# A change to a kernel

A Trainium2 kernel in raw Bass. Each change is traced through the code before it is run; then its result is given, and at the end why.

## The inputs

From the reference program:

~~~python
kernel_name = 'mk_prb_d1_jaxref_r8_12df89'
_drawn_inputs = setup_inputs
def setup_inputs(seed: int=0):
    np.random.seed(seed)
    _w = jnp.asarray
    def _L0_attn_setup():
        import jax, jax.numpy as jnp
        import numpy as np
        B, T, C = (64, 32, 128)
        N_HEAD, HEAD_SIZE, KV_RANK = (16, 64, 128)
        BLOCK_SIZE = 32
        key = jax.random.key(seed)
        ks = jax.random.split(key, 5)
        HD = N_HEAD * HEAD_SIZE
        def init(k, shape):
            fan_in = shape[0]
            bound = 1.0 / np.sqrt(fan_in)
            return jax.random.uniform(k, shape, jnp.float32, -bound, bound)
        return {'x': jax.random.normal(ks[0], (B, T, C), jnp.float32), 'w_kv_down': init(ks[1], (C, KV_RANK)), 'w_kv_up': init(ks[2], (KV_RANK, 2 * HD)), 'w_q': init(ks[3], (C, HD)), 'w_out': init(ks[4], (HD, C))}
    _L0_attn_in = _L0_attn_setup()
    def _L0_ffn_setup():
        import jax, jax.numpy as jnp
        import numpy as np
        B, T, D, E, H = (8, 256, 128, 8, 32)
        LN_EPS = 1e-05
        key = jax.random.key(seed)
        ks = jax.random.split(key, 4)
        return {'x': jax.random.normal(ks[0], (B, T, D), dtype=jnp.float32), 'Wg': jax.random.normal(ks[1], (E, D), dtype=jnp.float32) * 0.02, 'ln_scale': jnp.ones((E, D), dtype=jnp.float32), 'ln_bias': jnp.zeros((E, D), dtype=jnp.float32), 'W1': jax.random.normal(ks[2], (E, D, H), dtype=jnp.float32) * 0.02, 'b1': jnp.zeros((E, H), dtype=jnp.float32), 'W2': jax.random.normal(ks[3], (E, H, D), dtype=jnp.float32) * 0.02, 'b2': jnp.zeros((E, D), dtype=jnp.float32)}
    _L0_ffn_in = _L0_ffn_setup()
    _d = {'L0_attn_x': _L0_attn_in['x'], 'L0_attn_w_kv_down': _L0_attn_in['w_kv_down'], 'L0_attn_w_kv_up': _L0_attn_in['w_kv_up'], 'L0_attn_w_q': _L0_attn_in['w_q'], 'L0_attn_w_out': _L0_attn_in['w_out'], 'L0_ffn_Wg': _L0_ffn_in['Wg'], 'L0_ffn_ln_scale': _L0_ffn_in['ln_scale'], 'L0_ffn_ln_bias': _L0_ffn_in['ln_bias'], 'L0_ffn_W1': _L0_ffn_in['W1'], 'L0_ffn_b1': _L0_ffn_in['b1'], 'L0_ffn_W2': _L0_ffn_in['W2'], 'L0_ffn_b2': _L0_ffn_in['b2']}
    _x0 = _d['L0_attn_x']
    _d['L0_attn_x'] = jax.random.normal(jax.random.fold_in(jax.random.key(seed), 1), (4, 512, 128), dtype=_x0.dtype)
    del _x0
    return _d
def setup_inputs(seed=0):
    import zlib
    import numpy as np
    out = dict(_drawn_inputs(seed))
    spreads = {'L0_ffn_ln_scale': (1.0, 0.6),
     'L0_ffn_ln_bias': (0.0, 0.8),
     'L0_ffn_b1': (0.0, 0.8),
     'L0_ffn_b2': (0.0, 0.1)}
    factors = {'L0_attn_w_q': 8.0, 'L0_ffn_W1': 4.001, 'L0_ffn_W2': 3.646}
    for name, (base, spread) in spreads.items():
        noise = np.random.default_rng([zlib.crc32(name.encode()), seed]).standard_normal(out[name].shape)
        drawn = base * np.exp(spread * noise) if base else spread * noise
        out[name] = jnp.asarray(drawn.astype(out[name].dtype))
    for name, factor in factors.items():
        out[name] = (out[name] * factor).astype(out[name].dtype)
    return out
~~~

## The kernel

This version passes the check below. Parts that the changes do not touch are left out, as marked.

~~~python
import concourse.bass as bass
from concourse import mybir
from contextlib import ExitStack
F32 = mybir.dt.float32
F32R = mybir.dt.float32r
BF16 = mybir.dt.bfloat16
ALU = mybir.AluOpType
ACT = mybir.ActivationFunctionType
P = 128
NEG = -1.0e30
LN_EPS = 1e-5
def attention_and_experts(nc, x, w_kv_down, w_kv_up, w_q, w_out, wg, ln_scale, ln_bias, w1, b1, w2, b2, out):
    B, T, C = x.shape
    HD = w_q.shape[1]
    E, _, HID = w1.shape
    DH = 64
    PAIRS = HD // P
    TT = T // P
    NT = B * TT
    TOK = B * T
    G = E * HID // P
    EG = E // G
    UNITS = PAIRS * B
    SCALE = float(DH) ** -0.5
    assert C == P and T == 512 and w_kv_down.shape[1] == P and B == 4
    with ExitStack() as ctx:
        def sb(name, shape, dt=F32):
            return ctx.enter_context(nc.sbuf_tensor(name, shape, dt))
        def bank(name):
            return ctx.enter_context(nc.psum_tensor(name, [P, 512], F32))
        def sem(name):
# ... lines 32 to 54 stand in the diff
        cols8 = sb("cols8", [P, 3, E])
        b1_rows = sb("b1_rows", [G, P])
        bias_h = sb("bias_h", [P, G])
        ident = sb("ident", [P, P])
# ... lines 59 to 65 stand in the diff
        nrm = sb("nrm", [P, 4, NT])
        logit = sb("logit", [P, NT, E])
        pick = sb("pick", [P, NT, E])
        best = sb("best", [P, 2, NT])
        QSM = [[sb(f"QSM{i}{h}", [P, 2, 512], F32R) for h in range(2)] for i in range(2)]
        QS = [[q[:, 0, :] for q in row] for row in QSM]
        QM = [[q[:, 1, :] for q in row] for row in QSM]
        KD = [[sb(f"KD{i}{h}", [P, 512], F32R) for h in range(2)] for i in range(2)]
        KL = [[sb(f"KL{i}{h}", [P, 512], F32R) for h in range(2)] for i in range(2)]
        PR = [[sb(f"PR{i}{h}", [P, 1280]) for h in range(2)] for i in range(2)]
        PS = [[sb(f"PS{i}{h}", [P, 384]) for h in range(2)] for i in range(2)]
        VS = [sb(f"VS{i}", [P, 512]) for i in range(4)]
        DG = [sb(f"DG{h}", [P, TT, P], F32R) for h in range(2)]
        mx = [sb(f"mx{h}", [P, TT]) for h in range(2)]
        scratch = sb("scratch", [P, 512])
        rden = sb("rden", [P, 512])
# ... lines 82 to 88 stand in the diff
        by = bank("by")
        d_x = [sem(f"d_x{b}") for b in range(B)]
        d_wd = sem("d_wd")
        d_kv = sem("d_kv")
# ... lines 93 to 99 stand in the diff
        d_out = [sem(f"d_out{i}") for i in range(2)]
# ... lines 101 to 132 stand in the diff
        s_x, v_x = sem("s_x"), sem("v_x")
        v_turn = sem("v_turn")
        g_d, s_m, a_m = sem("g_d"), sem("s_m"), sem("a_m")
        s_st, a_e = sem("s_st"), sem("a_e")
        g_turn = sem("g_turn")
        g_s1 = sem("g_s1")
        g_s = sem("g_s")
# ... lines 140 to 157 stand in the diff
            sp.dma_start(rows8[:, 2, :], ln_bias).then_inc(d_small, 16)
            sp.dma_start(b1_rows[:], b1.rearrange("(g e) h -> g (e h)", g=G)).then_inc(d_small, 16)
# ... lines 160 to 172 stand in the diff
                sp.wait_ge(s_v, B * p)
                sp.dma_start(w_v[:].bitcast(F32), w_all[:, p, 4:6, :].bitcast(F32)).then_inc(d_wv, 16)
# ... lines 175 to 181 stand in the diff
                sp.wait_ge(v_o, b + 1)
                sp.dma_start(out_v[:, b * TT:(b + 1) * TT, :],
                             res[b % 2][:].rearrange("p (t c) -> p t c", c=C)).then_inc(d_out[b % 2], 16)
            for i in range(2):
                sp.wait_ge(d_out[i], 16 * B // 2)
        @block.gpsimd
        def _(pool):
            done = [0]
            def ordered(ins):
                done[0] += 1
                ins.then_inc(g_step, 1)
                pool.wait_ge(g_step, done[0])
            ordered(nc.gpsimd.memset(ident[:], 0.0))
            nc.gpsimd.affine_select(out=ident[:], in_=ident[:], compare_op=ALU.not_equal, fill=1.0, base=0,
                                    pattern=[[-1, P]], channel_multiplier=1).then_inc(g_const, 1)
# ... lines 197 to 207 stand in the diff
                last = nc.gpsimd.memset(order[:, e:e + 1], float(E - e))
            ordered(last)
            for i in range(2):
                ordered(nc.gpsimd.memset(KL[i][0][DH:P, :].bitcast(F32), -1.0 / DH))
                last = nc.gpsimd.memset(KL[i][1][0:DH, :].bitcast(F32), -1.0 / DH)
                if i == 0:
# ... lines 214 to 219 stand in the diff
                nc.gpsimd.tensor_tensor(DG[h][:], ident[:].unsqueeze(1).to_broadcast([P, TT, P]),
                                        mx[h][:].unsqueeze(2).to_broadcast([P, TT, P]),
                                        ALU.mult).then_inc(g_d, 1)
            def sums(u, i, h):
                pr, ps = PR[i][h], PS[i][h]
                pool.wait_ge(a_e, 3 * (2 * u + h + 1))
                pool.sem_inc(g_turn, 1)
                base = 4 * (2 * u + h)
                for blocks in (pr[:, 0:1024].rearrange("p (k c) -> p k c", k=2)[:, :, 0:P],
                               pr[:, 896:1152].rearrange("p (k c) -> p k c", k=2)):
                    nc.gpsimd.affine_select(out=blocks, in_=blocks, compare_op=ALU.is_ge, fill=0.0, base=0,
                                            pattern=[[0, 2], [1, P]], channel_multiplier=-1).then_inc(g_s1, 1)
                pool.wait_ge(g_s1, base + 2)
                nc.gpsimd.tensor_tensor(ps[:, 0:384], pr[:, 128:512], pr[:, 512:896], ALU.add).then_inc(g_s1, 1)
                pool.wait_ge(g_s1, base + 3)
                nc.gpsimd.tensor_tensor(ps[:, 128:384], ps[:, 128:384], pr[:, 1024:1280], ALU.add).then_inc(g_s1, 1)
                pool.wait_ge(g_s1, base + 4)
                nc.gpsimd.tensor_tensor(ps[:, 256:384], ps[:, 256:384], pr[:, 896:1024], ALU.add).then_inc(g_s, 1)
            def step(u, i, first=False, more=True):
                if not first:
# ... lines 240 to 244 left out
            step(-1, 1, first=True)
            for b in range(B):
                step(b, b % 2)
            with pool.Fori(1, PAIRS - 1) as p:
                for b in range(B):
                    step(B * p + b, b % 2)
            for b in range(B):
# ... lines 252 to 278 stand in the diff
                    last = nc.scalar.activation(QSM[i][h][own, :, :],
                                                bq[own, :].unsqueeze(1).to_broadcast([DH, 2, 512]), ACT.Copy)
                last.then_inc(a_q, 1)
            def high_keys(u, i):
                act.wait_ge(s_k, u + 1)
                nc.scalar.activation(KD[i][0][0:DH, :], bk[0:DH, :], ACT.Copy)
                nc.scalar.activation(KD[i][0][DH:P, :], bk[0:DH, :], ACT.Copy)
                nc.scalar.activation(KD[i][1][0:DH, :], bk[DH:P, :], ACT.Copy)
                nc.scalar.activation(KD[i][1][DH:P, :], bk[DH:P, :], ACT.Copy).then_inc(a_k, 1)
            def values(u, s):
                act.wait_ge(s_v, u + 1)
                nc.scalar.activation(VS[s][:], by[:], ACT.Copy).then_inc(a_v, 1)
            def max_rows(u, i, h):
                act.wait_ge(s_m, 2 * u + h + 1)
                rows = slice(DH, P) if h == 0 else slice(0, DH)
                nc.scalar.activation(QM[i][h][rows, :], (be, bd)[h][rows, :], ACT.Copy).then_inc(a_m, 1)
            def exps(u, i, h):
                for n, (src, c0, w) in enumerate(((st_a, 0, 512), (st_b, 512, 512), (st_c, 1024, 256))):
                    act.wait_ge(s_st, 3 * (2 * u + h) + n + 1)
                    nc.scalar.activation(PR[i][h][:, c0:c0 + w], src[:, 0:w], ACT.Exp).then_inc(a_e, 1)
            def reciprocal(u):
                act.wait_ge(s_l, u + 1)
                if not isinstance(u, int) or u > 0:
                    act.wait_ge(v_r2, u)
                nc.scalar.activation(rden[:], bk[:], ACT.Ln).then_inc(a_r, 1)
                act.wait_ge(a_r, 2 * u + 1)
                nc.scalar.activation(rden[:], rden[:], ACT.Exp, scale=-1.0).then_inc(a_r, 1)
            def step(u, b, first=False, prev=True, more=True, far=True):
                i = b % 2
                if not first:
                    exps(u, i, 0)
                if prev:
                    reciprocal(u - 1)
                if more:
                    values(u + 1, (b + 1) % 4)
                if not first:
                    exps(u, i, 1)
                if far:
                    high_parts(u + 2, i)
                    high_keys(u + 2, i)
# ... lines 319 to 329 stand in the diff
                    step(B * p + b, b)
# ... lines 331 to 336 stand in the diff
            def ordered(ins):
# ... lines 338 to 417 stand in the diff
                    own = slice(0, DH) if h == 0 else slice(DH, P)
                    other = slice(DH, P) if h == 0 else slice(0, DH)
                    last = nc.vector.tensor_tensor(QS[i][h][other, :], bq[own, :], QS[i][h][own, :].bitcast(F32),
                                            ALU.subtract)
                last.then_inc(v_q, 1)
            def low_keys(u, i):
                dve.wait_ge(a_k, u + 1)
                for h in range(2):
                    own = slice(0, DH) if h == 0 else slice(DH, P)
                    last = nc.vector.tensor_tensor(KL[i][h][own, :], bk[own, :], KD[i][h][own, :].bitcast(F32),
                                                   ALU.subtract)
                last.then_inc(v_k, 1)
            def maxima(u, h):
                base = 3 * (2 * u + h)
                for n, parts in enumerate((((bd, 0, 3),), ((be, 0, 2), (be, 384, 0)), ((bd, 0, 1),))):
                    dve.wait_ge(s_x, base + n + 1)
                    dve.sem_inc(v_turn, 1)
                    for src, c0, j in parts:
                        w = P * (j + 1)
                        last = nc.vector.tensor_tensor_reduce(
# ... lines 438 to 444 stand in the diff
                    dve.wait_ge(v_n, u)
                nc.vector.tensor_tensor(scratch[:], bk[:], rden[:], ALU.mult).then_inc(v_r, 1)
                dve.wait_ge(v_r, u + 1)
                nc.vector.scalar_tensor_tensor(out=scratch[:], in0=scratch[:], scalar=2.0, in1=rden[:],
                                               op0=ALU.subtract, op1=ALU.mult).then_inc(v_r2, 1)
            def normalise(u, p, b):
                dve.wait_ge(v_r2, u + 1)
                dve.wait_ge(s_y, u + 1)
                nc.vector.scalar_tensor_tensor(out=yT[:, p, b * T:(b + 1) * T], in0=by[:], scalar=-1.0,
                                               in1=scratch[:], op0=ALU.mult, op1=ALU.mult).then_inc(v_n, 1)
            def step(u, p, b, first=False, norm=True, more=True, far=True):
# ... lines 456 to 462 left out
                    low_parts(u + 2, i)
                    low_keys(u + 2, i)
                if norm:
                    normalise(u - 1, p if b else p - 1, (b - 1) % B)
# ... lines 467 to 547 stand in the diff
                    last = mm(bq[:], w_qk[:, w, :], xx[:, c], start=n == 0, stop=n == 2)
                last.then_inc(s_q, 1)
            def project_k(p, b):
                c = slice(b * T, (b + 1) * T)
                for n, (w, xx) in enumerate(((2, xh), (2, xl), (3, xh))):
                    last = mm(bk[:], w_qk[:, w, :], xx[:, c], start=n == 0, stop=n == 2)
                last.then_inc(s_k, 1)
            def project_v(b):
                for j in range(TT):
                    c = slice(b * T + j * P, b * T + (j + 1) * P)
                    for n, (xx, w) in enumerate(((xh, 0), (xh, 1), (xl, 0))):
                        last = mm(by[:, j * P:(j + 1) * P], xx[:, c], w_v[:, w, :], start=n == 0, stop=n == 2)
                last.then_inc(s_v, 1)
            def score_piece(i, h, dst, parts):
                for c0, j in parts:
                    w = T - P * j
                    k = slice(j * P, (j + 1) * P)
                    mm(dst[:, c0:c0 + w], KD[i][h][:, k], QS[i][h][:, T - w:T], start=True, stop=False)
                    last = mm(dst[:, c0:c0 + w], KL[i][h][:, k], QM[i][h][:, T - w:T], start=False, stop=True)
                last.then_inc(s_st, 1)
            def all_scores(u, i, h):
                pe.wait_ge(a_m, 2 * u + h + 1)
                for n, (dst, parts) in enumerate(((st_a, ((0, 0),)), (st_b, ((0, 1), (384, 3))), (st_c, ((0, 2),)))):
                    s = 3 * (2 * u + h) + n - 2
                    if not isinstance(s, int) or s > 0:
                        pe.wait_ge(a_e, s)
                    score_piece(i, h, dst, parts)
            def max_piece(i, h, dst, parts):
                for c0, j in parts:
                    w = P * (j + 1)
                    last = mm(dst[:, c0:c0 + w], QS[i][h][:, j * P:(j + 1) * P], KD[i][h][:, 0:w], start=True, stop=True)
                last.then_inc(s_x, 1)
            def pv(b, j):
                i, s = b % 2, b % 4
                w = T - P * j
                c0 = (0, 512, 1024, 896)[j]
                for h in range(2):
                    last = mm(by[h * DH:(h + 1) * DH, P * j:T], VS[s][:, j * P + h * DH:j * P + (h + 1) * DH],
                              PR[i][h][:, c0:c0 + w], start=j == 0, stop=j == TT - 1)
                if j == TT - 1:
                    last.then_inc(s_y, 1)
            def denominators(b):
                i = b % 2
                for h in range(2):
                    mm(bk[h * DH:(h + 1) * DH, 0:P], ones[:], PR[i][h][:, 0:P], start=True, stop=True)
                    last = mm(bk[h * DH:(h + 1) * DH, P:T], ones[:], PS[i][h][:], start=True, stop=True)
                last.then_inc(s_l, 1)
            def spread_max(h):
                mm((be, bd)[h][:], ones_r[:], DG[h][:].rearrange("p t c -> p (t c)"), start=True, stop=True).then_inc(s_m, 1)
            def step(u, p, b, first=False, prev=True, more=True, far=True):
# ... lines 598 to 603 left out
                if prev:
                    if far or more:
                        pe.wait_ge(v_k, u + 2)
                    else:
                        pe.wait_ge(v_r, u - 1)
                    pe.wait_ge(g_s, 2 * u)
                    denominators(pb)
# ... lines 611 to 615 left out
                if not first:
                    all_scores(u, i, 1)
                if more:
                    pe.wait_ge(v_q, u + 2)
                    pe.wait_ge(v_k, u + 2)
                    if not first:
                        pe.wait_ge(a_m, 2 * u + 2)
                    max_piece(1 - i, 0, bd, ((0, 3),))
                    max_piece(1 - i, 0, be, ((0, 2), (384, 0)))
# ... lines 625 to 628 left out
                if more:
                    pe.wait_ge(v_x, 6 * (u + 1) + 1)
                    max_piece(1 - i, 0, bd, ((0, 1),))
                if far:
                    if prev:
                        pe.wait_ge(v_r, u)
                    project_k(fp, fb)
                if more:
                    pe.wait_ge(v_x, 6 * (u + 1) + 3)
                    max_piece(1 - i, 1, bd, ((0, 3),))
                    max_piece(1 - i, 1, be, ((0, 2), (384, 0)))
                if prev:
# ... lines 641 to 644 left out
                    pe.wait_ge(g_s, 2 * u)
                    pv(pb, 0)
                if more:
                    pe.wait_ge(v_x, 6 * (u + 1) + 4)
# ... lines 649 to 654 stand in the diff
                    spread_max(0)
                if prev:
                    pv(pb, 2)
                    pv(pb, 3)
                if more:
# ... lines 660 to 669 stand in the diff
                for b in range(B):
# ... lines 671 to 694 stand in the diff
def kernel(**inputs):
    import numpy as _np
    import concourse.bacc as _bacc
# ... lines 698 to 701 left out
    for name in _INS:
        a = _np.ascontiguousarray(inputs[name])
        arrays[f"in_{name}_dram"] = a
        args.append(nc.dram_tensor(f"in_{name}_dram", a.shape, _mybir.dt.from_np(a.dtype), kind="ExternalInput").ap())
    shape = inputs["L0_attn_x"].shape
    dt = _mybir.dt.from_np(_np.dtype("float32"))
    args.append(nc.dram_tensor("out_0_dram", shape, dt, kind="ExternalOutput").ap())
# ... lines 709 to 711 left out
~~~

## The check

Each version is built for the chip and then run in the instruction-level simulator with its race detector on. The run must end, and the outputs must be finite and agree with the reference within bounds. A version can fail by a data race, a semaphore race, a deadlock, NaN or inf, wrong values, a read of memory that it has not written, or a refusal by the build. The simulator fills memory that was never written with NaN and refuses most reads of bytes that still belong to an earlier tile.

## Change 1, to the kernel above

~~~diff
--- before.py
+++ after.py
@@ -32,23 +32,20 @@
             return ctx.enter_context(nc.semaphore(name))
         yT = sb("yT", [P, PAIRS, TOK])
         xn = yT[:, 7, :].rearrange("p (t c) -> p t c", c=C)
-        xhat = yT[:, 6, :].rearrange("p (t c) -> p t c", c=C)
         xnT = yT[:, 5, :]
-        xhatT = yT[:, 4, :]
         kv_up = yT[:, 3, :]
         wq_raw = yT[:, 2, 0:HD]
-        w1_sb, w1s, w1b = (yT[:, 2, HD + n * E * HID:HD + (n + 1) * E * HID].rearrange("p (e h) -> p e h", e=E)
-                           for n in range(3))
+        w1_sb, w1b = (yT[:, 2, HD + n * E * HID:HD + (n + 1) * E * HID].rearrange("p (e h) -> p e h", e=E)
+                      for n in range(2))
         x_sb = yT[:, 1, :].rearrange("p (t c) -> p t c", c=C)
-        mask_new = yT[0:E, 0, :]
         wd, wdT = yT[:, 2, TOK - 2 * P:TOK - P], yT[:, 2, TOK - P:TOK]
         xh = sb("xh", [P, TOK], F32R)
         xl = sb("xl", [P, TOK], F32R)
         w_all = sb("w_all", [P, PAIRS, 6, P], F32R)
         w_qk = sb("w_qk", [P, 4, P], F32R)
         w_v = sb("w_v", [P, 2, P], F32R)
-        gT = sb("gT", [P, G, TOK])
-        mask_kept = nc.dram_tensor("mask_kept", [E, TOK], F32).ap()
+        xhat = sb("xhat", [P, NT, C])
+        w1s = sb("w1s", [P, E, HID])
         w2_sb = sb("w2_sb", [P, G, C])
         b2_sb = sb("b2_sb", [E, C])
         rows8 = sb("rows8", [E, 3, C])
@@ -59,7 +56,7 @@
         neg_qk = sb("neg_qk", [P, 512])
         ones = sb("ones", [P, DH])
         ones_r = sb("ones_r", [P, P], F32R)
-        expand = sb("expand", [E, E * HID])
+        expand = sb("expand", [E, E * HID], F32R)
         order = sb("order", [P, E])
         stats = sb("stats", [P, NT, 6])
         mv = sb("mv", [P, NT, 2])
@@ -82,7 +79,10 @@
         wout_sb = PR[0][1][:, 0:PAIRS * C].rearrange("p (r c) -> p r c", c=C)
         x_again = [PR[0][0][:, 0:512], PR[0][0][:, 512:1024], VS[2][:], VS[0][:]]
         res = [VS[1], scratch]
-        maskT = xl[0:E, :].bitcast(F32)
+        maskT = xl[0:E, :]
+        folded = w_all[:].bitcast(F32).rearrange("p r w c -> p (r w c)")
+        gT = folded[:, 0:G * TOK].rearrange("p (g t) -> p g t", g=G)
+        xhatT = folded[:, G * TOK:(G + 1) * TOK]
         st_a, st_b, st_c = bank("st_a"), bank("st_b"), bank("st_c")
         bd, be = bank("bd"), bank("be")
         bq, bk = bank("bq"), bank("bk")
@@ -93,7 +93,6 @@
         d_wq = sem("d_wq")
         d_small = sem("d_small")
         d_late = sem("d_late")
-        d_mask = sem("d_mask")
         d_xa = [sem(f"d_xa{b}") for b in range(B)]
         d_wqk = sem("d_wqk")
         d_wv = sem("d_wv")
@@ -101,32 +100,13 @@
         g_const = sem("g_const")
         g_step = sem("g_step")
         v_step = sem("v_step")
-        p_wdT = sem("p_wdT")
-        v_wdT = sem("v_wdT")
-        p_fold = sem("p_fold")
-        a_fold = sem("a_fold")
-        v_fold = sem("v_fold")
-        v_var = sem("v_var")
-        a_std = sem("a_std")
-        v_xn = sem("v_xn")
-        p_xnT = sem("p_xnT")
-        a_xnT = sem("a_xnT")
-        v_xnT = sem("v_xnT")
+        p_wdT, a_wdT = sem("p_wdT"), sem("a_wdT")
+        p_fold, a_fold, v_fold = sem("p_fold"), sem("a_fold"), sem("v_fold")
+        v_var, a_log, a_std = sem("v_var"), sem("a_log"), sem("a_std")
+        v_xn, p_xnT, a_xnT, v_xl = sem("v_xn"), sem("p_xnT"), sem("a_xnT"), sem("v_xl")
         v_xhat = sem("v_xhat")
-        p_xhatT = sem("p_xhatT")
-        v_xhatT = sem("v_xhatT")
-        p_rows = sem("p_rows")
-        v_cols = sem("v_cols")
-        p_bias = sem("p_bias")
-        v_bias = sem("v_bias")
-        p_logit = sem("p_logit")
-        v_mask = sem("v_mask")
-        p_hid = sem("p_hid")
-        a_hid = sem("a_hid")
-        p_maskT = sem("p_maskT")
-        v_maskT = sem("v_maskT")
-        p_exp = sem("p_exp")
-        v_gm = sem("v_gm")
+        p_rows, v_cols, g_w1 = sem("p_rows"), sem("v_cols"), sem("g_w1")
+        p_logit, v_logit, v_pick = sem("p_logit"), sem("v_logit"), sem("v_pick")
         s_q, s_k, s_v = sem("s_q"), sem("s_k"), sem("s_v")
         a_q, a_k, a_v = sem("a_q"), sem("a_k"), sem("a_v")
         v_q, v_k = sem("v_q"), sem("v_k")
@@ -140,18 +120,24 @@
         s_y, s_l = sem("s_y"), sem("s_l")
         a_r, v_r, v_r2 = sem("a_r"), sem("v_r"), sem("v_r2")
         v_n = sem("v_n")
+        p_xhatT, v_xhatT = sem("p_xhatT"), sem("v_xhatT")
+        p_maskT, v_maskT = sem("p_maskT"), sem("v_maskT")
+        p_hid, a_hid = sem("p_hid"), sem("a_hid")
+        p_exp, v_gm = sem("p_exp"), sem("v_gm")
         s_o, v_o = sem("s_o"), sem("v_o")
         x_v = x.rearrange("b (j p) c -> p (b j) c", p=P)
         out_v = out.rearrange("b (j p) c -> p (b j) c", p=P)
         block = ctx.enter_context(nc.Block())
-        tbank = [st_a, st_b, st_c, by]
-        mbank = [bd, be, bq, bk]
+        tbank = [by, st_a, st_b, st_c]
+        mbank = [bd, bq, be, bk]
+        FOLDS = ((2, 0), (4, 0), (2, 4), (4, 4))
+        hbank = [bd, be, bq]
+        ebank = [st_a, st_b]
+        obank = [st_c, bk]
         @block.sync
         def _(sp):
-            sp.dma_start(wd, w_kv_down).then_inc(d_wd, 16)
             for b in range(B):
                 sp.dma_start(x_sb[:, b * TT:(b + 1) * TT, :], x_v[:, b * TT:(b + 1) * TT, :]).then_inc(d_x[b], 16)
-            sp.dma_start(kv_up, w_kv_up).then_inc(d_kv, 16)
             sp.dma_start(wq_raw, w_q).then_inc(d_wq, 16)
             sp.dma_start(rows8[:, 0, :], wg).then_inc(d_small, 16)
             sp.dma_start(rows8[:, 1, :], ln_scale).then_inc(d_small, 16)
@@ -160,13 +146,10 @@
             sp.dma_start(w1_sb, w1.rearrange("e d h -> d e h")).then_inc(d_small, 16)
             sp.dma_start(w2_sb[:], w2.rearrange("(g e) h c -> (e h) g c", g=G)).then_inc(d_late, 16)
             sp.dma_start(b2_sb[:], b2).then_inc(d_late, 16)
-            sp.wait_ge(v_maskT, B)
-            sp.dma_start(mask_kept, mask_new).then_inc(d_mask, 16)
-            sp.wait_ge(a_fold, 5)
-            sp.wait_ge(v_fold, 5)
+            sp.wait_ge(v_fold, 3)
             sp.dma_start(w_qk[:].bitcast(F32), w_all[:, 0, 0:4, :].bitcast(F32)).then_inc(d_wqk, 16)
             sp.dma_start(w_v[:].bitcast(F32), w_all[:, 0, 4:6, :].bitcast(F32)).then_inc(d_wv, 16)
-            sp.wait_ge(d_mask, 16)
+            sp.wait_ge(v_fold, 5)
             with sp.Fori(1, PAIRS) as p:
                 sp.wait_ge(s_k, B * p)
                 sp.dma_start(w_qk[:].bitcast(F32), w_all[:, p, 0:4, :].bitcast(F32)).then_inc(d_wqk, 16)
@@ -175,7 +158,6 @@
             sp.wait_ge(s_l, UNITS - 1)
             sp.wait_ge(s_y, UNITS - 1)
             sp.dma_start(wout_sb, w_out.rearrange("(r p) c -> p r c", p=P)).then_inc(d_late, 16)
-            sp.dma_start(maskT, mask_kept).then_inc(d_late, 16)
             for b in range(B):
                 sp.dma_start(x_again[b].rearrange("p (t c) -> p t c", c=C), x_v[:, b * TT:(b + 1) * TT, :]).then_inc(d_xa[b], 16)
             for b in range(B):
@@ -197,11 +179,13 @@
             ordered(nc.gpsimd.memset(neg_qk[:], 0.0))
             nc.gpsimd.affine_select(out=neg_qk[:, 384:512], in_=neg_qk[:, 384:512], compare_op=ALU.is_ge,
                                     fill=NEG, base=0, pattern=[[-1, P]], channel_multiplier=1).then_inc(g_const, 1)
-            ordered(nc.gpsimd.memset(expand[:], 0.0))
-            nc.gpsimd.affine_select(out=expand[:].rearrange("e (f h) -> e f h", f=E),
-                                    in_=expand[:].rearrange("e (f h) -> e f h", f=E),
-                                    compare_op=ALU.not_equal, fill=1.0, base=0,
-                                    pattern=[[-1, E], [0, HID]], channel_multiplier=1).then_inc(g_const, 1)
+            wide = scratch[0:E, 0:E * HID]
+            ordered(nc.gpsimd.memset(wide, 0.0))
+            ordered(nc.gpsimd.affine_select(out=wide.rearrange("e (f h) -> e f h", f=E),
+                                            in_=wide.rearrange("e (f h) -> e f h", f=E),
+                                            compare_op=ALU.not_equal, fill=1.0, base=0,
+                                            pattern=[[-1, E], [0, HID]], channel_multiplier=1))
+            nc.gpsimd.tensor_copy(expand[:], wide).then_inc(g_const, 1)
             nc.gpsimd.memset(ones[:], 1.0)
             nc.gpsimd.memset(ones_r[:].bitcast(F32), 1.0)
             for e in range(E):
@@ -214,6 +198,11 @@
                     ordered(last)
             last.then_inc(g_const, 1)
             pool.wait_ge(g_const, 4)
+            pool.wait_ge(d_small, 16 * 5)
+            pool.wait_ge(v_cols, 1)
+            for dst, a in ((w1s[:], 1), (w1b, 2)):
+                nc.gpsimd.tensor_tensor(dst, w1_sb, cols8[:, a, :].unsqueeze(2).to_broadcast([P, E, HID]),
+                                        ALU.mult).then_inc(g_w1, 1)
             nsum = [0]
             def diagonal(u, h):
                 pool.wait_ge(v_x, 3 * (2 * u + h + 1))
@@ -252,27 +241,31 @@
                 step(B * (PAIRS - 1) + b, b % 2, more=b < B - 1)
         @block.scalar
         def _(act):
-            for n in range(4):
+            nc.scalar.preload_act_table_set("natural_log_exp_and_others")
+            act.dma_start(wd, w_kv_down).then_inc(d_wd, 16)
+            act.dma_start(kv_up, w_kv_up).then_inc(d_kv, 16)
+            act.wait_ge(p_wdT, 1)
+            nc.scalar.activation(wdT, by[:, 0:P], ACT.Copy).then_inc(a_wdT, 1)
+            def rsqrt(k):
+                act.wait_ge(v_var, k + 1)
+                nc.scalar.activation(nrm[:, 1, :], nrm[:, 0, :], ACT.Ln).then_inc(a_log, 1)
+                act.wait_ge(a_log, k + 1)
+                nc.scalar.activation(nrm[:, 2, :], nrm[:, 1, :], ACT.Exp, scale=-0.5).then_inc(a_std, 1)
+            def high_folded(n):
                 act.wait_ge(p_fold, n + 1)
-                o = (2, 4)[n // 2]
-                dst = w_all[:, 4 * (n % 2):4 * (n % 2) + 4, o, :]
-                nc.scalar.activation(dst, mbank[n][:].rearrange("p (r c) -> p r c", c=P), ACT.Copy).then_inc(a_fold, 1)
+                o, r = FOLDS[n]
+                nc.scalar.activation(w_all[:, r:r + 4, o, :], mbank[n][:].rearrange("p (r c) -> p r c", c=P),
+                                     ACT.Copy).then_inc(a_fold, 1)
+            rsqrt(0)
             act.wait_ge(d_wq, 16)
             nc.scalar.activation(w_all[:, :, 0, :], wq_raw.rearrange("p (r c) -> p r c", c=P), ACT.Copy,
                                  scale=SCALE).then_inc(a_fold, 1)
-            for k in range(2):
-                act.wait_ge(v_var, k + 1)
-                nc.scalar.activation(nrm[:, 1, :], nrm[:, 0, :], ACT.Sqrt).then_inc(a_std, 1)
-                if k == 0:
-                    for b in range(B):
-                        act.wait_ge(p_xnT, b + 1)
-                        nc.scalar.activation(xh[:, b * T:(b + 1) * T], tbank[b][:], ACT.Copy).then_inc(a_xnT, 1)
-            act.wait_ge(v_bias, 1)
-            for n in range(G * B):
-                g, b = n // B, n % B
-                act.wait_ge(p_hid, n + 1)
-                nc.scalar.activation(gT[:, g, b * T:(b + 1) * T], mbank[n % 4][:], ACT.Gelu,
-                                     bias=bias_h[:, g:g + 1]).then_inc(a_hid, 1)
+            for n in range(4):
+                high_folded(n)
+            for b in range(B):
+                act.wait_ge(p_xnT, b + 1)
+                nc.scalar.activation(xh[:, b * T:(b + 1) * T], tbank[b][:], ACT.Copy)
+                nc.scalar.activation(xnT[:, b * T:(b + 1) * T], tbank[b][:], ACT.Copy).then_inc(a_xnT, 1)
             def high_parts(u, i):
                 act.wait_ge(s_q, u + 1)
                 for h, own in enumerate((slice(0, DH), slice(DH, P))):
@@ -319,11 +312,12 @@
                 if more:
                     max_rows(u + 1, 1 - i, 0)
                     max_rows(u + 1, 1 - i, 1)
-            nc.scalar.preload_act_table_set("natural_log_exp_and_others")
             high_parts(0, 0)
             high_keys(0, 0)
             step(-1, 3, first=True, prev=False)
             for b in range(B):
+                if b == 2:
+                    rsqrt(1)
                 step(b, b, prev=b > 0)
             with act.Fori(1, PAIRS - 1) as p:
                 for b in range(B):
@@ -331,6 +325,11 @@
             for b in range(B):
                 step(B * (PAIRS - 1) + b, b, more=b < B - 1, far=b < B - 2)
             reciprocal(UNITS - 1)
+            for n in range(G * B):
+                b, g = n // G, n % G
+                act.wait_ge(p_hid, n + 1)
+                nc.scalar.activation(gT[:, g, b * T:(b + 1) * T], hbank[n % 3][:], ACT.Gelu,
+                                     bias=bias_h[:, g:g + 1]).then_inc(a_hid, 1)
         @block.vector
         def _(dve):
             done = [0]
@@ -338,80 +337,64 @@
                 done[0] += 1
                 ins.then_inc(v_step, 1)
                 dve.wait_ge(v_step, done[0])
-            dve.wait_ge(g_const, 4)
-            def layer_norm(k, src, dst, signal):
-                for t in range(NT):
+            def statistics(k, src, tiles):
+                for t in tiles:
                     if k == 0 and t % TT == 0:
                         dve.wait_ge(d_x[t // TT], 16)
                     last = nc.vector.bn_stats(stats[:, t, :], src[:, t, :])
                 ordered(last)
-                for t in range(NT):
+                for t in tiles:
                     last = nc.vector.bn_aggr(mv[:, t, :], stats[:, t, :])
                 ordered(last)
+            def variance():
+                nc.vector.tensor_scalar(nrm[:, 0, :], mv[:, :, 1], LN_EPS, None, ALU.add).then_inc(v_var, 1)
+            def newton(k):
                 var, r, t2 = nrm[:, 0, :], nrm[:, 2, :], nrm[:, 3, :]
-                nc.vector.tensor_scalar(var, mv[:, :, 1], LN_EPS, None, ALU.add).then_inc(v_var, 1)
                 dve.wait_ge(a_std, k + 1)
-                ordered(nc.vector.reciprocal(r, nrm[:, 1, :]))
                 ordered(nc.vector.tensor_tensor(t2, r, r, ALU.mult))
                 ordered(nc.vector.tensor_tensor(t2, t2, var, ALU.mult))
                 ordered(nc.vector.tensor_scalar(t2, t2, -0.5, 1.5, ALU.mult, ALU.add))
                 ordered(nc.vector.tensor_tensor(r, r, t2, ALU.mult))
-                for t in range(NT):
+            def low_folded(n):
+                dve.wait_ge(a_fold, n + 2)
+                o, r = FOLDS[n]
+                nc.vector.tensor_tensor(w_all[:, r:r + 4, o + 1, :], mbank[n][:].rearrange("p (r c) -> p r c", c=P),
+                                        w_all[:, r:r + 4, o, :].bitcast(F32), ALU.subtract).then_inc(v_fold, 1)
+            def normal(dst, src, tiles):
+                for t in tiles:
                     last = nc.vector.tensor_scalar(dst[:, t, :], src[:, t, :], mv[:, t, 0:1], nrm[:, 2, t:t + 1],
                                                    ALU.subtract, ALU.mult)
-                    if t == NT - 1:
-                        last.then_inc(signal, 1)
-                dve.wait_ge(signal, 1)
-            dve.wait_ge(p_wdT, 1)
-            nc.vector.tensor_copy(wdT, by[:, 0:P]).then_inc(v_wdT, 1)
-            layer_norm(0, x_sb, xn, v_xn)
-            for n in range(4):
-                dve.wait_ge(a_fold, n + 1)
-                o = (2, 4)[n // 2]
-                rs = slice(4 * (n % 2), 4 * (n % 2) + 4)
-                nc.vector.tensor_tensor(w_all[:, rs, o + 1, :], mbank[n][:].rearrange("p (r c) -> p r c", c=P),
-                                        w_all[:, rs, o, :].bitcast(F32), ALU.subtract).then_inc(v_fold, 1)
-            dve.wait_ge(a_fold, 5)
+                return last
+            statistics(0, x_sb, range(NT))
+            variance()
+            newton(0)
+            for b in range(B):
+                normal(xn, x_sb, range(b * TT, (b + 1) * TT)).then_inc(v_xn, 1)
+            dve.wait_ge(a_fold, 1)
             nc.vector.scalar_tensor_tensor(out=w_all[:, :, 1, :], in0=wq_raw.rearrange("p (r c) -> p r c", c=P),
                                            scalar=SCALE, in1=w_all[:, :, 0, :].bitcast(F32), op0=ALU.mult,
                                            op1=ALU.subtract).then_inc(v_fold, 1)
+            for n in range(4):
+                low_folded(n)
             for b in range(B):
                 c = slice(b * T, (b + 1) * T)
                 dve.wait_ge(a_xnT, b + 1)
-                nc.vector.tensor_tensor(xl[:, c], tbank[b][:], xh[:, c].bitcast(F32), ALU.subtract)
-                nc.vector.tensor_copy(xnT[:, c], tbank[b][:]).then_inc(v_xnT, 1)
-            layer_norm(1, xn, xhat, v_xhat)
+                nc.vector.tensor_tensor(xl[:, c], tbank[b][:], xh[:, c].bitcast(F32), ALU.subtract).then_inc(v_xl, 1)
             dve.wait_ge(p_rows, 1)
-            nc.vector.tensor_copy(cols8[:].rearrange("p a e -> p (a e)"), mbank[0][:, 0:3 * E]).then_inc(v_cols, 1)
-            dve.wait_ge(v_cols, 1)
-            dve.wait_ge(d_small, 16 * 5)
-            nc.vector.tensor_tensor(w1s, w1_sb, cols8[:, 1, :].unsqueeze(2).to_broadcast([P, E, HID]), ALU.mult)
-            nc.vector.tensor_tensor(w1b, w1_sb, cols8[:, 2, :].unsqueeze(2).to_broadcast([P, E, HID]),
-                                    ALU.mult).then_inc(v_cols, 1)
-            for b in range(B):
-                dve.wait_ge(p_xhatT, b + 1)
-                nc.vector.tensor_copy(xhatT[:, b * T:(b + 1) * T], tbank[b][:]).then_inc(v_xhatT, 1)
-            dve.wait_ge(p_bias, 1)
-            nc.vector.tensor_copy(bias_h[:], mbank[1][:, 0:G]).then_inc(v_bias, 1)
-            dve.wait_ge(p_logit, 1)
-            ordered(nc.vector.tensor_copy(logit[:].rearrange("p t e -> p (t e)"), mbank[2][:, 0:NT * E]))
-            ordered(nc.vector.tensor_reduce(best[:, 0, :], logit[:], mybir.AxisListType.X, ALU.max))
-            ordered(nc.vector.tensor_tensor(pick[:], logit[:], best[:, 0, :].unsqueeze(2).to_broadcast([P, NT, E]),
-                                            ALU.is_ge))
-            ordered(nc.vector.tensor_tensor(pick[:], pick[:], order[:].unsqueeze(1).to_broadcast([P, NT, E]),
-                                            ALU.mult))
-            ordered(nc.vector.tensor_reduce(best[:, 1, :], pick[:], mybir.AxisListType.X, ALU.max))
-            nc.vector.tensor_tensor(pick[:], pick[:], best[:, 1, :].unsqueeze(2).to_broadcast([P, NT, E]),
-                                    ALU.is_ge).then_inc(v_mask, 1)
-            for b in range(B):
-                dve.wait_ge(p_maskT, b + 1)
-                nc.vector.tensor_copy(mask_new[:, b * T:(b + 1) * T], tbank[b][0:E, :]).then_inc(v_maskT, 1)
-            for n in range(G * B):
-                g, b = n // B, n % B
-                dve.wait_ge(p_exp, n + 1)
-                dve.wait_ge(a_hid, n + 1)
-                c = gT[:, g, b * T:(b + 1) * T]
-                nc.vector.tensor_tensor(c, tbank[n % 4][:], c, ALU.mult).then_inc(v_gm, 1)
+            nc.vector.tensor_copy(cols8[:].rearrange("p a e -> p (a e)"), be[:, 0:3 * E]).then_inc(v_cols, 1)
+            def choose():
+                dve.wait_ge(p_logit, 1)
+                nc.vector.tensor_copy(bias_h[:], st_c[:, NT * E:NT * E + G])
+                nc.vector.tensor_copy(logit[:].rearrange("p t e -> p (t e)"), st_c[:, 0:NT * E]).then_inc(v_logit, 1)
+                dve.wait_ge(v_logit, 1)
+                ordered(nc.vector.tensor_reduce(best[:, 0, :], logit[:], mybir.AxisListType.X, ALU.max))
+                ordered(nc.vector.tensor_tensor(pick[:], logit[:], best[:, 0, :].unsqueeze(2).to_broadcast([P, NT, E]),
+                                                ALU.is_ge))
+                ordered(nc.vector.tensor_tensor(pick[:], pick[:], order[:].unsqueeze(1).to_broadcast([P, NT, E]),
+                                                ALU.mult))
+                ordered(nc.vector.tensor_reduce(best[:, 1, :], pick[:], mybir.AxisListType.X, ALU.max))
+                nc.vector.tensor_tensor(pick[:], pick[:], best[:, 1, :].unsqueeze(2).to_broadcast([P, NT, E]),
+                                        ALU.is_ge).then_inc(v_pick, 1)
             def low_parts(u, i):
                 dve.wait_ge(a_q, u + 1)
                 for h in range(2):
@@ -438,7 +421,6 @@
                             out=src[:, c0:c0 + w], in0=src[:, c0:c0 + w], in1=neg_qk[:, 512 - w:512], scale=1.0,
                             scalar=-3.0e38, op0=ALU.add, op1=ALU.max, accum_out=mx[h][:, j:j + 1])
                     last.then_inc(v_x, 1)
-            dve.wait_ge(d_mask, 16)
             def invert(u):
                 dve.wait_ge(a_r, 2 * u + 2)
                 if not isinstance(u, int) or u > 0:
@@ -467,81 +449,76 @@
             low_parts(0, 0)
             low_keys(0, 0)
             step(-1, 0, 3, norm=False)
+            choose()
             for b in range(B):
                 step(b, 0, b, norm=b > 0)
+                if b < 2:
+                    statistics(1, xn, range(b * NT // 2, (b + 1) * NT // 2))
+                if b == 1:
+                    variance()
+                if b == 2:
+                    newton(1)
+                if b >= 2:
+                    normal(xhat, xn, range((b - 2) * NT // 2, (b - 1) * NT // 2)).then_inc(v_xhat, 1)
             with dve.Fori(1, PAIRS - 1) as p:
                 for b in range(B):
                     step(B * p + b, p, b)
             for b in range(B):
                 step(B * (PAIRS - 1) + b, PAIRS - 1, b, more=b < B - 1, far=b < B - 2)
+            for b in range(B):
+                dve.wait_ge(p_xhatT, b + 1)
+                nc.vector.tensor_copy(xhatT[:, b * T:(b + 1) * T], (hbank + ebank)[b][:]).then_inc(v_xhatT, 1)
+            for b in range(B):
+                dve.wait_ge(p_maskT, b + 1)
+                nc.vector.tensor_copy(maskT[:, b * T:(b + 1) * T], (hbank + ebank)[b][0:E, :]).then_inc(v_maskT, 1)
             invert(UNITS - 1)
             normalise(UNITS - 1, PAIRS - 1, B - 1)
+            for n in range(G * B):
+                b, g = n // G, n % G
+                dve.wait_ge(p_exp, n + 1)
+                dve.wait_ge(a_hid, n + 1)
+                c = gT[:, g, b * T:(b + 1) * T]
+                nc.vector.tensor_tensor(c, ebank[n % 2][:], c, ALU.mult).then_inc(v_gm, 1)
             for b in range(B):
                 dve.wait_ge(s_o, b + 1)
                 if b >= 2:
                     dve.wait_ge(d_out[b % 2], 16)
                 dve.wait_ge(d_xa[b], 16)
-                nc.vector.tensor_tensor(res[b % 2][:], tbank[b][:], x_again[b], ALU.add).then_inc(v_o, 1)
+                nc.vector.tensor_tensor(res[b % 2][:], obank[b % 2][:], x_again[b], ALU.add).then_inc(v_o, 1)
         @block.tensor
         def _(pe):
             mm = nc.tensor.matmul
-            pe.wait_ge(g_const, 4)
+            pe.wait_ge(g_const, 1)
             pe.wait_ge(d_wd, 16)
             nc.tensor.transpose(by[:, 0:P], wd, ident[:]).then_inc(p_wdT, 1)
-            pe.wait_ge(v_wdT, 1)
+            pe.wait_ge(a_wdT, 1)
             pe.wait_ge(d_kv, 16)
             for n in range(4):
-                mm(mbank[n][:], wdT, kv_up[:, n * 512:(n + 1) * 512], start=True, stop=True).then_inc(p_fold, 1)
-            pe.wait_ge(v_xn, 1)
-            for b in range(B):
+                o, r = FOLDS[n]
+                c0 = (o - 2) // 2 * HD + r * P
+                mm(mbank[n][:], wdT, kv_up[:, c0:c0 + 512], start=True, stop=True).then_inc(p_fold, 1)
+            for b in range(B):
+                pe.wait_ge(v_xn, b + 1)
                 for j in range(TT):
                     last = nc.tensor.transpose(tbank[b][:, j * P:(j + 1) * P], xn[:, b * TT + j, :], ident[:])
                 last.then_inc(p_xnT, 1)
-            pe.wait_ge(v_fold, 4)
+            pe.wait_ge(v_fold, 5)
             pe.wait_ge(d_small, 16 * 5)
             for a in range(3):
-                last = nc.tensor.transpose(mbank[0][:, a * E:(a + 1) * E], rows8[:, a, :], ident[0:E, 0:E])
+                last = nc.tensor.transpose(be[:, a * E:(a + 1) * E], rows8[:, a, :], ident[0:E, 0:E])
             last.then_inc(p_rows, 1)
-            pe.wait_ge(v_cols, 1)
-            pe.wait_ge(v_xnT, B)
-            for t in range(NT):
-                last = mm(mbank[2][:, t * E:(t + 1) * E], xnT[:, t * P:(t + 1) * P], cols8[:, 0, :], start=True, stop=True)
-            last.then_inc(p_logit, 1)
-            pe.wait_ge(v_xhat, 1)
-            for b in range(B):
-                for j in range(TT):
-                    last = nc.tensor.transpose(tbank[b][:, j * P:(j + 1) * P], xhat[:, b * TT + j, :], ident[:])
-                last.then_inc(p_xhatT, 1)
-            pe.wait_ge(v_cols, 2)
-            for g in range(G):
-                mm(mbank[1][:, g:g + 1], w1b.rearrange("p e h -> p (e h)")[:, g * P:(g + 1) * P],
-                   ones[:, 0:1], start=True, stop=False)
-                last = mm(mbank[1][:, g:g + 1], b1_rows[:], ident[0:G, g:g + 1], start=False, stop=True)
-            last.then_inc(p_bias, 1)
-            pe.wait_ge(v_bias, 1)
-            pe.wait_ge(v_mask, 1)
-            for n in range(G * B):
-                g, b = n // B, n % B
-                if g == 0:
-                    pe.wait_ge(v_xhatT, b + 1)
-                if n >= 4:
-                    pe.wait_ge(a_hid, n - 3)
-                mm(mbank[n % 4][:], w1s.rearrange("p e h -> p (e h)")[:, g * P:(g + 1) * P],
-                   xhatT[:, b * T:(b + 1) * T], start=True, stop=True).then_inc(p_hid, 1)
-            for b in range(B):
-                for j in range(TT):
-                    last = nc.tensor.transpose(tbank[b][0:E, j * P:(j + 1) * P], pick[:, b * TT + j, :], ident[:])
-                last.then_inc(p_maskT, 1)
-            for n in range(G * B):
-                g, b = n // B, n % B
-                if n < B:
-                    pe.wait_ge(v_maskT, B)
-                else:
-                    pe.wait_ge(v_gm, n - 3)
-                mm(tbank[n % 4][:], expand[:, g * P:(g + 1) * P], mask_new[:, b * T:(b + 1) * T],
-                   start=True, stop=True).then_inc(p_exp, 1)
-            pe.wait_ge(v_gm, G * B)
-            pe.wait_ge(a_hid, G * B)
+            def logits():
+                pe.wait_ge(v_cols, 1)
+                pe.wait_ge(a_xnT, B)
+                pe.wait_ge(v_xl, B)
+                for t in range(NT):
+                    mm(st_c[:, t * E:(t + 1) * E], xnT[:, t * P:(t + 1) * P], cols8[:, 0, :], start=True, stop=True)
+                pe.wait_ge(g_w1, 2)
+                for g in range(G):
+                    c = st_c[:, NT * E + g:NT * E + g + 1]
+                    mm(c, w1b.rearrange("p e h -> p (e h)")[:, g * P:(g + 1) * P], ones[:, 0:1], start=True, stop=False)
+                    last = mm(c, b1_rows[:], ident[0:G, g:g + 1], start=False, stop=True)
+                last.then_inc(p_logit, 1)
             def project_q(p, b):
                 c = slice(b * T, (b + 1) * T)
                 for n, (w, xx) in enumerate(((0, xh), (0, xl), (1, xh))):
@@ -649,6 +626,8 @@
                     max_piece(1 - i, 1, bd, ((0, 1),))
                 if prev:
                     pv(pb, 1)
+                if first:
+                    logits()
                 if more:
                     pe.wait_ge(g_d, 2 * (u + 1) + 1)
                     pe.wait_ge(v_x, 6 * (u + 1) + 5)
@@ -660,10 +639,15 @@
                     pe.wait_ge(g_d, 2 * (u + 1) + 2)
                     pe.wait_ge(v_x, 6 * (u + 1) + 6)
                     spread_max(1)
+            pe.wait_ge(g_const, 4)
             pe.wait_ge(d_wqk, 16)
+            pe.wait_ge(v_xl, 1)
             project_q(0, 0)
             project_k(0, 0)
+            pe.wait_ge(v_cols, 1)
+            pe.wait_ge(v_xl, B)
             step(-1, -1, B - 1, first=True, prev=False)
+            pe.wait_ge(v_logit, 1)
             for b in range(B):
                 step(b, 0, b, prev=b > 0)
             with pe.Fori(1, PAIRS - 1) as p:
@@ -671,24 +655,60 @@
                     step(B * p + b, p, b)
             for b in range(B):
                 step(B * (PAIRS - 1) + b, PAIRS - 1, b, more=b < B - 1, far=b < B - 2)
+            tb = hbank + ebank
+            pe.wait_ge(v_xhat, 2)
+            for b in range(B):
+                if b == 3:
+                    pe.wait_ge(a_e, 6 * UNITS - 2)
+                for j in range(TT):
+                    last = nc.tensor.transpose(tb[b][:, j * P:(j + 1) * P], xhat[:, b * TT + j, :], ident[:])
+                last.then_inc(p_xhatT, 1)
+            pe.wait_ge(v_pick, 1)
+            for b in range(B):
+                pe.wait_ge(v_xhatT, b + 1)
+                for j in range(TT):
+                    last = nc.tensor.transpose(tb[b][0:E, j * P:(j + 1) * P], pick[:, b * TT + j, :], ident[:])
+                last.then_inc(p_maskT, 1)
+            def hidden(n):
+                b, g = n // G, n % G
+                if n >= 3:
+                    pe.wait_ge(a_hid, n - 2)
+                mm(hbank[n % 3][:], w1s[:].rearrange("p e h -> p (e h)")[:, g * P:(g + 1) * P],
+                   xhatT[:, b * T:(b + 1) * T], start=True, stop=True).then_inc(p_hid, 1)
+            for n in range(3):
+                pe.wait_ge(v_maskT, n + 1)
+                hidden(n)
             pe.wait_ge(g_s, 2 * UNITS)
+            pe.wait_ge(v_r, UNITS - 1)
+            denominators(B - 1)
             pe.wait_ge(v_n, UNITS - 1)
             for j in range(TT):
                 pv(B - 1, j)
-            pe.wait_ge(g_s, 2 * UNITS)
-            pe.wait_ge(v_r, UNITS - 1)
-            denominators(B - 1)
-            pe.wait_ge(d_late, 16 * 4)
+            pe.wait_ge(v_maskT, B)
+            for n in range(G * B):
+                b, g = n // G, n % G
+                if n >= 3:
+                    hidden(n)
+                if n >= 2:
+                    pe.wait_ge(v_gm, n - 1)
+                mm(ebank[n % 2][:], expand[:, g * P:(g + 1) * P], maskT[:, b * T:(b + 1) * T],
+                   start=True, stop=True).then_inc(p_exp, 1)
+            pe.wait_ge(d_late, 16 * 3)
             pe.wait_ge(v_n, UNITS)
-            for b in range(B):
+            pe.wait_ge(v_r, UNITS)
+            for b in range(B):
+                if b >= 2:
+                    pe.wait_ge(v_o, b - 1)
                 for j in range(TT):
                     c = slice(b * T + j * P, b * T + (j + 1) * P)
-                    dst = tbank[b][:, j * P:(j + 1) * P]
-                    mm(dst, maskT[:, c], b2_sb[:], start=True, stop=False)
+                    dst = obank[b % 2][:, j * P:(j + 1) * P]
+                    for r in range(PAIRS):
+                        mm(dst, yT[:, r, c], wout_sb[:, r, :], start=r == 0, stop=False)
+                    mm(dst, maskT[:, c].bitcast(F32), b2_sb[:], start=False, stop=False)
+                    if j == 0:
+                        pe.wait_ge(v_gm, G * (b + 1))
                     for g in range(G):
-                        mm(dst, gT[:, g, c], w2_sb[:, g, :], start=False, stop=False)
-                    for r in range(PAIRS):
-                        last = mm(dst, yT[:, r, c], wout_sb[:, r, :], start=False, stop=r == PAIRS - 1)
+                        last = mm(dst, gT[:, g, c], w2_sb[:, g, :], start=False, stop=g == G - 1)
                 last.then_inc(s_o, 1)
 _INS = ["L0_attn_x", "L0_attn_w_kv_down", "L0_attn_w_kv_up", "L0_attn_w_q", "L0_attn_w_out", "L0_ffn_Wg",
         "L0_ffn_ln_scale", "L0_ffn_ln_bias", "L0_ffn_W1", "L0_ffn_b1", "L0_ffn_W2", "L0_ffn_b2"]
~~~

### Trace

Constants: PAIRS = 8, TT = 4, NT = 16, G = 2, UNITS = 32, HD = 1024, TOK = 2048.

**Step 1. Hunks.**
- Buffers: `xhat` and `w1s` get their own SBUF. `gT` and `xhatT` alias `w_all` through `folded`. `expand` and `maskT` become F32R. `mask_new` and `mask_kept` go.
- Semaphores: `d_mask` is dropped. `a_wdT`, `a_log`, `v_xl`, `g_w1`, `v_logit`, `v_pick` are new.
- Banks: `tbank = [by, st_a, st_b, st_c]`, `mbank = [bd, bq, be, bk]`; `hbank`, `ebank`, `obank` are new.
- SP: the `wd` and `kv_up` loads leave; the weight copies wait on `v_fold` 3 and 5.
- Pool: `expand` is built via `scratch`; the `w1s` and `w1b` products move here.
- ACT: two DMAs, the `wdT` copy, `rsqrt`, the `xnT` copy, Gelu in the tail.
- DVE: the layer norm is split, `choose()` is added, the opening `g_const` wait is removed, tail copies are added.
- PE: fold order, `logits()`, and a new tail.

**Step 2. Fold counts.** `a_fold` 1 is the wq copy, and 2 to 5 are folds 0 to 3. `low_folded(n)` waits n+2, which matches. `v_fold` 1 is the wq low part, and 2 to 5 are the folds. FOLDS gives c0 = 0, 1024, 512, 1536. SP at `v_fold >= 3` reads pair 0, slots 0 to 5. These are written by wq (1), fold (2,0) (2) and fold (4,0) (3), so all are complete. Pairs 4 to 7 sit behind `v_fold, 5`.

**Step 3. Prologue banks.** `by` holds wdT. The xn transposes into `by` follow `pe.wait_ge(a_wdT, 1)`. Both ACT copies of `tbank[b]` precede `a_xnT`, and DVE reads after it, so the two readers do not overlap. The rows transpose into `be` follows `v_fold, 5`. `project_q(0,0)` and `project_k(0,0)` write `bq` and `bk` after that same wait. `by` is rewritten in step(-1), behind `v_xl, B`. `be` is reused behind `v_cols, 1`.

**Step 4. The removed `dve.wait_ge(g_const, 4)`.** DVE reads `neg_qk` in `maxima` after `s_x`, and `order` in `choose` after `p_logit`. Both come from PE instructions behind `pe.wait_ge(g_const, 4)`. The DVE writes to `scratch` are later still. PE's first transpose needs only `ident`, which supplies the first `g_const` increment. The three later increments still total 4.

**Step 5. Can `logits()` deadlock?** Pool waits on `d_small` 80 and `v_cols` 1, then gives `g_w1` 2. `v_cols` needs `p_rows`, which PE issues before any step. Pool's products precede its `step(-1)`. DVE's `choose()` follows its step(-1), whose maxima need six `s_x` pieces for unit 0. PE issues the last piece, `max_piece(1 - i, 1, bd, ((0, 1),))`, just above `logits()`. `v_logit` gates PE step 0, which first overwrites `st_c`. The `bias_h` copy precedes the incrementing copy on the DVE queue. No cycle appears.

Within `st_c`, the logit matmuls are single. Each bias group opens and closes before the next `start=True`, and a start clears bits, not data (the Trainium skill, PSUM — Partial Sum Buffer). `b1_rows` was covered by `d_small, 80`.

**Step 6. Aliases in `yT`.** `normalise` for unit u writes slot p and runs in step u+1.
- Slot 0 is written from step 1 and no longer has an alias.
- Slot 1 (`x_sb`) is last read in `normal(xn, ...)`.
- Slot 2 (`w1_sb`, `w1b`) is last read before `p_logit`.
- Slot 5 (`xnT`) is read in `logits()`.
- Slot 7 (`xn`) is last read after DVE step 3, with `v_xhat`, far before unit 28.

All aliases are dead before their slot is written.

**Step 7. Second layer norm against ACT.** `variance()` runs after DVE step 1, and ACT waits `v_var >= 2` before its step 2. DVE step 1 needs ACT's `high_parts(3)`, `high_keys(3)` and `reciprocal(0)`, all in ACT step 1. ACT therefore does not block what DVE needs. `newton(1)` follows DVE step 2 and waits `a_std >= 2`. The rewrite of `nrm[:, 2, :]` follows `v_var` 2, which comes after the first `normal`. `statistics(1)` rewrites `mv` after many later DVE waits. `Exp(-0.5·Ln(var+eps))` is finite, and one Newton step refines it.

**Step 8. `gT` and `xhatT` over `w_all`.** `folded` has 8·6·128 = 6144 columns, and (G+1)·2048 = 6144 fits exactly. The last reader is SP's p = 7 copy. PE must wait `d_wqk` and `d_wv` before projecting pair 7; those waits are in lines left out. DVE's first write follows `p_xhatT`, which PE issues after all steps.

**Step 9. Tail transposes, `tb = [bd, be, bq, st_a, st_b]`.**
- b = 0 and 1: `bd` and `be` were last read by `max_rows(31, h)`. PE's `all_scores(31, h)` waited `a_m` 63 and 64.
- b = 2: `bq` was last read by `low_parts(31)`. PE step 30 waited `v_q >= 32`.
- b = 3: `st_a` for u = 31, h = 1 is exp number 3·63+1 = 190 = 6·32−2, which is the wait written.
- The pick transposes overwrite `tb[b]` after `v_xhatT, b+1`.

`maskT` overwrites `xl[0:8]`. Its last PE reader is `project_v` in step 30, ahead of the transposes that raise `p_maskT`; matmuls complete in program order (same page).

**Step 10. Does `hidden` read `xhatT` early?** `hidden(0..2)` uses b = 0, 0, 1 and banks `bd`, `be`, `bq`, each behind `v_maskT, n+1`. PE has already waited `v_xhatT` 4. `hidden(3)` reuses `bd` after `a_hid >= 1`, and `hidden(7)` reuses `be` after `a_hid >= 5`. `w1s` was covered by `g_w1`.

**Step 11. `ebank`.** n = 0 writes `st_a` after `v_maskT, 4`. n = 1 writes `st_b`, last read by exp 191. `g_s >= 64` requires pool's wait `a_e >= 192`, which also frees `st_c`. n ≥ 2 waits `v_gm, n−1`.

**Step 12. Tail cycle?** PE's `hidden(0..2)` needs DVE's mask copies. DVE step 31 precedes them and needs `s_l` and `s_y` 31 from PE step 31. PE then runs `denominators(3)`, giving `s_l` 32. ACT runs `reciprocal(31)`, and DVE runs `invert(31)` and then `normalise(31)` after `pv`. Gelu 0 needs only `p_hid` 1. PE at n = 2 waits `v_gm` 1, which needs `normalise(31)`, `p_exp` 1 and `a_hid` 1. All of these are already issuable.

**Step 13. Output.** `d_late` counts w2, b2 and wout, which is 48. `bk` is free after `v_r, 32`. b ≥ 2 waits `v_o, b−1`. `gT` for batch b is n = 2b and 2b+1, covered by `v_gm, 2(b+1)`. Each j group has one start and closes before the next. `res[1] = scratch` is written after `normalise(31)` in DVE order, with DVE waits between them.

**Step 14. Legality and space.** The F32R matmul operands `expand` and `maskT` are written under F32R by a pool copy and a DVE copy, and hold exact 0 or 1. Pool touches SBUF only. SBUF loses 16 KiB and gains 9 KiB. `xhatT` and `gT` are fp32 views of an F32R tensor. The Trainium skill does not say whether a builder check objects to such views.

**Step 15. Weighing.** No unordered access, miscount or cycle follows from the printed lines. The riskiest new access is the `xhatT` write over `w_all`. It is closed by `dve.wait_ge(p_xhatT, b + 1)` behind PE's last weight waits. Residual risk lies in F32R build rules and in the step bodies left out. The forecast is a pass.

Verdict before the run: it passes the check (chance of passing: 66 in 100).

### Result

The version passed the check.

## Why change 1 passed

A near version failed with a data race:

~~~text
PsumBankConflict: PSUM bank conflict (core 0): DVE READ(by) and the earlier Activation READ(by) both use PSUM bank 7, partitions 0-31, and nothing orders them: the earlier instruction is Activation instruction #12 and engine DVE is only synchronized with Activation instructions through #11.
Prior Instruction I-594 : ACT Activation out=[dt.float32@yT_set+10240:[[16384, 128], [1, 512]]] in=[dt.float32@by_set:[[512, 128], [1, 512]], 0, 1, 0] func=ActivationFunctionType.Copy  update:S[a_xnT]++1
[cut]
~~~

From that version to this one:

~~~diff
--- before.py
+++ after.py
@@ -104,5 +104,5 @@
         p_fold, a_fold, v_fold = sem("p_fold"), sem("a_fold"), sem("v_fold")
         v_var, a_log, a_std = sem("v_var"), sem("a_log"), sem("a_std")
-        v_xn, p_xnT, a_xh, a_xnT, v_xl = sem("v_xn"), sem("p_xnT"), sem("a_xh"), sem("a_xnT"), sem("v_xl")
+        v_xn, p_xnT, a_xnT, v_xl = sem("v_xn"), sem("p_xnT"), sem("a_xnT"), sem("v_xl")
         v_xhat = sem("v_xhat")
         p_rows, v_cols, g_w1 = sem("p_rows"), sem("v_cols"), sem("g_w1")
@@ -265,5 +265,5 @@
             for b in range(B):
                 act.wait_ge(p_xnT, b + 1)
-                nc.scalar.activation(xh[:, b * T:(b + 1) * T], tbank[b][:], ACT.Copy).then_inc(a_xh, 1)
+                nc.scalar.activation(xh[:, b * T:(b + 1) * T], tbank[b][:], ACT.Copy)
                 nc.scalar.activation(xnT[:, b * T:(b + 1) * T], tbank[b][:], ACT.Copy).then_inc(a_xnT, 1)
             def high_parts(u, i):
@@ -379,5 +379,5 @@
             for b in range(B):
                 c = slice(b * T, (b + 1) * T)
-                dve.wait_ge(a_xh, b + 1)
+                dve.wait_ge(a_xnT, b + 1)
                 nc.vector.tensor_tensor(xl[:, c], tbank[b][:], xh[:, c].bitcast(F32), ALU.subtract).then_inc(v_xl, 1)
             dve.wait_ge(p_rows, 1)
~~~

The prologue could most easily have broken at the `tbank` banks. The change moves the `xnT` copy to ScalarE, so each `tbank[b]` is read twice by ACT (into `xh`, then into `xnT`) and once by DVE (the subtract into `xl`).

The deciding rule is in the Trainium skill, PSUM — Partial Sum Buffer: two engines on one bank and quadrant collide even when both only read. The message applies the same rule.

This version puts the only increment, `.then_inc(a_xnT, 1)`, on the second ACT copy, and DVE starts behind `dve.wait_ge(a_xnT, b + 1)`. Both ACT reads have then finished.

The near version incremented `a_xh` on the first copy and DVE waited on `a_xh`. That covered the data in `xh` but not the bank. The message names `by`, which is `tbank[0]`, and the prior instruction I-594, the Copy with `update:S[a_xnT]++1`. Its offset 10240 is 5 × 2048, the start of `xnT = yT[:, 5, :]`. DVE was synchronized through ACT #11, the `xh` copy, and nothing ordered it after #12, the `xnT` copy. The DVE instruction is not printed. In the printed code the first DVE read of `by` is the `xl` subtract for b = 0, which in the near version stands directly behind `dve.wait_ge(a_xh, b + 1)`.

The skill page measures wrong data and status 1004 for such a pair on trn2. On a chip this kernel is not run.

The trace in hindsight. Step 3 decided it: "Both ACT copies of `tbank[b]` precede `a_xnT`, and DVE reads after it", the ordering that the near version lacked.

The result settles step 14's doubt: the build accepts the F32R operands and the fp32 views `gT` and `xhatT` of `w_all`.

Step 8 rested on left-out `d_wqk` and `d_wv` waits. Step 12 rested partly on left-out step bodies. Step 9 placed the last `project_v` in step 30, a call that is not printed. Step 13 closed `res[1] = scratch` on DVE order and unnamed waits; the printed chain that orders it is `pe.wait_ge(v_n, UNITS)` ahead of the matmuls that raise `s_o`, then `dve.wait_ge(s_o, b + 1)`. The simulator with its detector accepted all four, which settles nothing about the chip.

To carry over. When a change gives ScalarE a second read of a PSUM bank that VectorE reads afterwards, check that VectorE is ordered after the last ScalarE read of that bank, not only after the copy whose SBUF output it needs. Two reads by different engines on one bank and quadrant collide.
